# A change to a kernel

A Trainium2 kernel in raw Bass. Each change is traced through the code before it is run; then its result is given, and at the end why.

## The inputs

From the reference program:

~~~python
kernel_name = 'mk_seq_preln_d1_jaxref_r8_8e9254'
~~~

The reference program's inputs, by name, type and shape:

~~~text
L0_attn_hidden_states: float32 [16, 256, 256]
L0_attn_Wq: float32 [256, 256]
L0_attn_Wk: float32 [256, 256]
L0_attn_Wv: float32 [256, 256]
L0_attn_Wo: float32 [256, 256]
L0_attn_gamma: float32 [16]
L0_attn_beta: float32 [16]
L0_ffn_gate_w: float32 [64, 256]
L0_ffn_gate_up_proj: float32 [64, 256, 192]
L0_ffn_down_proj: float32 [64, 96, 256]
L0_ffn_shared_gate_w: float32 [192, 256]
L0_ffn_shared_up_w: float32 [192, 256]
L0_ffn_shared_down_w: float32 [256, 192]
~~~

## The kernel

This version passes the check below. Parts that the changes do not touch are left out, as marked.

~~~python
from contextlib import ExitStack
import numpy as np
import concourse.bass as bass
from concourse import mybir
F32, F16, BF16 = mybir.dt.float32, mybir.dt.float16, mybir.dt.bfloat16
I32, U32 = mybir.dt.int32, mybir.dt.uint32
ALU = mybir.AluOpType
ACT = mybir.ActivationFunctionType
AX = mybir.AxisListType.X
P = 128
NB, T, H = 16, 256, 256
NT = NB * T
HEADS, D = 16, 16
E, K, CAP = 64, 6, 64
I2 = 96
EPS = 1e-5
PAIRS = E // 2
ROW = H + E
ROWS = NT + P
U = 8
C_ID, C_BLK, C_TRI, C_ONE = 0, 128, 160, 288
C_DIAG, C_IOTA, C_P1, C_DUMP, C_HALF = 416, 432, 440, 441, 449
C_N = 453
def constants():
    c = np.zeros((P, C_N), np.float32)
    p = np.arange(P)
    c[:, C_ID:C_ID + P] = np.eye(P)
    for i in range(8):
        c[16 * i:16 * i + 16, C_BLK + i] = 1.0 / D
    c[:, C_TRI:C_TRI + P] = p[:, None] < p[None, :]
    c[:, C_ONE:C_ONE + P] = 1.0
    c[:, C_DIAG:C_DIAG + 16] = (p[:, None] // 8) == np.arange(16)
    c[:, C_IOTA:C_IOTA + 8] = np.arange(8)
    c[:, C_P1] = p + 1
    c[:, C_DUMP:C_DUMP + 8] = NT + 1 + (p[:, None] % 16) * 8 + np.arange(8)
    low = p < 64
    c[:, C_HALF] = low
    c[:, C_HALF + 1] = np.where(low, 0, NT + p)
    c[:, C_HALF + 2] = ~low
    c[:, C_HALF + 3] = np.where(low, NT + p, 0)
    return c
class Step:
    def __init__(self, n, parity):
        self.n, self.parity = n, parity
    def batch(self, offset):
        return self.n + offset, (self.parity + offset) % 2
def need(eng, sem, count):
    if isinstance(count, int) and count <= 0:
        return
    eng.wait_ge(sem, count)
def plain_wait(eng, ready, *counts):
    counts = [c for c in counts if not isinstance(c, int)]
    if counts:
        for c in counts:
            eng.to_reg(c)
        eng.wait_ge(ready, 1)
def block_kernel(nc, x, wq, wk, wv, wo, gamma, beta, wg, wgu, wdn, wsg, wsu, wsd, const, out):
    with ExitStack() as ctx:
        def sb(name, shape, dt=F32):
            return ctx.enter_context(nc.sbuf_tensor(name, shape, dt))
        sems = {}
        def sem(name):
            if name not in sems:
                sems[name] = ctx.enter_context(nc.semaphore(name))
            return sems[name]
        def dram(name, shape, dt=F32):
            return nc.dram_tensor(name, shape, dt, kind="Internal").ap()
        q_stack_d = [dram(f"q_stack_d{i}", (HEADS * 4 * D, T), F16) for i in range(2)]
        k_stack_d = [dram(f"k_stack_d{i}", (HEADS * 4 * D, T), F16) for i in range(2)]
        rows_d = dram("rows_d", (ROWS, ROW))
        acc_d = [dram(f"acc_d{i}", (ROWS, H)) for i in range(2)]
        table_d = dram("table_d", (E * CAP,))
        bank = [ctx.enter_context(nc.psum_tensor(f"bank{i}", [P, 512], F32)) for i in range(8)]
        S_BANK, O_BANK, G_BANK = bank[0:4], bank[4], bank[5:8]
        cst = sb("cst", [P, C_N])
        ident = cst[:, C_ID:C_ID + P]
# ... lines 77 to 79 left out
        x_all = sb("x_all", [P, 2 * NB, H])
# ... lines 81 to 116 left out
        a_sq = sb("a_sq", [P, 8, 384])
# ... lines 118 to 142 left out
        before = [sb(f"before{i}", [P, E], BF16) for i in range(2)]
        both = sb("both", [P, E], BF16)
# ... lines 145 to 156 left out
        tab_u = sb("tab_u", [P, 4, 8])
        tab_r = sb("tab_r", [PAIRS, P])
        slot_tok = sb("slot_tok", [P, PAIRS], U32)
        slot_a = sb("slot_a", [P, PAIRS], U32)
        slot_b = sb("slot_b", [P, PAIRS], U32)
        idx_g = sb("idx_g", [P, U], U32)
        idx_a = sb("idx_a", [P, U], U32)
        idx_b = sb("idx_b", [P, U], U32)
        zero = sb("zero", [P, ROW])
        w_gu = [sb(f"w_gu{i}", [P, 2, 2, 2 * I2]) for i in range(U)]
        w_dn = [sb(f"w_dn{i}", [I2, 2, H]) for i in range(U)]
        spare = a_sq[:].rearrange("p s m -> p (s m)")
        g_x = [spare[:, ROW * i:ROW * i + ROW] for i in range(4)]
        g_xt = [spare[:, 4 * ROW + H * i:4 * ROW + H * i + H].rearrange("p (c s) -> p c s", c=2) for i in range(2)]
        e_o = [spare[:, 4 * ROW + 2 * H + H * i:4 * ROW + 3 * H + H * i] for i in range(4)]
        e_th = [sb(f"e_th{i}", [P, I2]) for i in range(2)]
        e_t1 = [sb(f"e_t1{i}", [P, I2]) for i in range(2)]
        e_h = [sb(f"e_h{i}", [P, I2]) for i in range(2)]
        e_ht = [sb(f"e_ht{i}", [I2, P]) for i in range(2)]
        f_a = [x_all[:, 4 * i:4 * i + 4, :] for i in range(2)]
        f_b = [x_all[:, 8 + 4 * i:12 + 4 * i, :] for i in range(2)]
        x_d = x.rearrange("b (t p) h -> b p t h", p=P)
        out_d = out.rearrange("b (t p) h -> (b t) p h", p=P)
        rows_t = rows_d[0:NT, :].rearrange("(b t p) h -> b p t h", t=2, p=P)
        acc0_t = acc_d[0][0:NT, :].rearrange("(b t p) h -> b p t h", t=2, p=P)
        def pairs_of_blocks(ap):
            return ap.rearrange("p (s d) -> p s d", d=D)
        USES = ["xtr", "pos", "otr0", "otr1", "q", "k", "ontr", "var", "wo", "vtr", "v",
                "x2tr", "sg", "su", "gate", "so", "cmp0", "cmp1"]
        STAGE = {"xtr": 1, "q": 1, "k": 1, "var": 1, "vtr": 1, "v": 1, "otr0": -1, "otr1": -1, "ontr": -1,
                 "wo": -1, "x2tr": -2, "sg": -2, "su": -2, "gate": -2, "so": -2, "pos": -3, "cmp0": -3, "cmp1": -3}
        def g_bank(use):
            return G_BANK[USES.index(use) % 3]
        def active(s, offset):
            return not isinstance(s.n, int) or 0 <= s.n + offset < NB
        def bank_free(pe, s, use):
            i = USES.index(use)
            for back in range(1, 7):
                j = i - 3 * back
                prev, steps = USES[j % 18], (0 if j >= 0 else 1)
                b = s.n - steps + STAGE[prev]
                if isinstance(b, int) and not 0 <= b < NB:
                    continue
                pe.wait_ge(sem(prev + "_read"), b + 1)
                return
        block = ctx.enter_context(nc.Block())
        def pipeline(eng, body, first=-2):
            for n in range(first, 4):
                body(Step(n, n % 2))
            with eng.Fori(2, 6) as i:
                body(Step(2 * i, 0))
                body(Step(2 * i + 1, 1))
            for n in range(12, NB + 3):
                body(Step(n, n % 2))
        def load_expert(sp, pair, u):
            sp.dma_start(w_gu[u][:], wgu[bass.ds(2 * pair, 2)].rearrange("e (c p) m -> p e c m", p=P)).then_inc(sem(f"w_expert{u}"), 16)
            sp.dma_start(w_dn[u][:], wdn[bass.ds(2 * pair, 2)].rearrange("e p h -> p e h")).then_inc(sem(f"w_expert{u}"), 16)
        def load_sum(sp, j, u):
            for a, f in ((0, f_a), (1, f_b)):
                src = acc_d[a][0:NT, :].rearrange("(j t p) h -> j p t h", t=4, p=P)
                sp.dma_start(f[u], src[bass.ds(j, 1)].rearrange("o p t h -> p (o t) h")).then_inc(sem(f"sum_in{u}"), 16)
        def store_sum(sp, j, u):
            dst = out.rearrange("b (t p) h -> (b t) p h", p=P).rearrange("(j t) p h -> j p t h", t=4)
            sp.dma_start(dst[bass.ds(j, 1)].rearrange("o p t h -> p (o t) h"), f_a[u]).then_inc(sem("sum_out"), 16)
        @block.sync
        def _(sp):
            sp.dma_start(cst[:], const).then_inc(sem("const_in"), 16)
            sp.dma_start(gb[:, 0, :], gamma.rearrange("(o d) -> o d", o=1).to_broadcast([P, D])).then_inc(sem("w_in"), 16)
            sp.dma_start(gb[:, 1, :], beta.rearrange("(o d) -> o d", o=1).to_broadcast([P, D])).then_inc(sem("w_in"), 16)
# ... lines 226 to 228 left out
            for b in range(2):
                sp.dma_start(x_all[:, 2 * b:2 * b + 2, :], x_d[b]).then_inc(sem(f"x_in{b}"), 16)
            sp.dma_start(x_all[:, 4:6, :], x_d[2]).then_inc(sem("x_in"), 16)
            sp.dma_start(wo_s[:], wo.rearrange("(c p) m -> p c m", p=P)).then_inc(sem("w_in"), 16)
            for i, (w, m) in enumerate(((wsg, 192), (wsu, 192), (wg, 64))):
                sp.dma_start(s_raw[:, :, 192 * i:192 * i + m],
                             w.rearrange("(c p) m -> p c m", p=P)).then_inc(sem("w_in"), 16)
            sp.dma_start(wsd_s[:], wsd.rearrange("(m p) h -> p m h", p=I2)).then_inc(sem("w_in"), 16)
            sp.wait_ge(sem("zeroed"), 1)
            sp.dma_start(rows_d[NT:ROWS, :], zero[:]).then_inc(sem("zero_out"), 16)
            sp.dma_start(acc_d[0][NT:ROWS, :], zero[:, 0:H]).then_inc(sem("zero_out"), 16)
            for i in range(ROWS // P):
                sp.dma_start(acc_d[1][i * P:(i + 1) * P, :], zero[:, 0:H]).then_inc(sem("zero_out"), 16)
            for i in range(U):
                load_expert(sp, i, i)
            def body(s):
                if active(s, 3) and not (isinstance(s.n, int) and s.n < 0):
                    b, _p = s.batch(3)
                    sp.wait_ge(sem("x_in"), 16 * (s.n + 1))
                    sp.dma_start(x_all[:, bass.ds(2 * b, 2), :],
                                 x_d[bass.ds(b, 1)].rearrange("o p t h -> p (o t) h")).then_inc(sem("x_in"), 16)
                if active(s, -3):
                    b, p = s.batch(-3)
                    sp.wait_ge(sem("so_read"), b + 1)
                    sp.dma_start(acc0_t[bass.ds(b, 1)].rearrange("o p t h -> p (o t) h"), y[p][:]).then_inc(sem("y_out"), 16)
                    sp.wait_ge(sem("row"), b + 1)
                    sp.dma_start(rows_t[bass.ds(b, 1)].rearrange("o p t h -> p (o t) h"), row[p][:]).then_inc(sem("row_out"), 16)
                if active(s, 1):
                    b, p = s.batch(1)
                    plain_wait(sp, sem("ready"), 32 * (b - 1))
                    need(sp, sem("stack_in"), 32 * (b - 1))
                    for name, src, dst, order in (("q", q_hl, q_stack_d, (0, 0, 1, 1)), ("k", k_hl, k_stack_d, (0, 1, 0, 1))):
                        sp.wait_ge(sem(name + "_read"), b + 1)
                        for r, part in enumerate(order):
                            for c in range(2):
                                d4 = dst[p].rearrange("(h r d) t -> r h d t", h=HEADS, r=4)
                                sp.dma_start(d4[r, 8 * c:8 * c + 8], src[p][:, part, c, :]).then_inc(sem("stack_out"), 16)
                    sp.wait_ge(sem("stack_out"), 256 * (b + 1))
                    need(sp, sem("score7"), b - 1)
                    sp.dma_start(q_st[p][:], q_stack_d[p].rearrange("(g q) t -> q g t", q=P)).then_inc(sem("stack_in"), 16)
                    sp.dma_start(k_st[p][:], k_stack_d[p].rearrange("(g q) t -> q g t", q=P)).then_inc(sem("stack_in"), 16)
# ... lines 270 to 272 left out
            sp.wait_ge(sem("table_out"), 16)
            sp.dma_start(tab_r[:], table_d.rearrange("(g p) -> g p", p=P)).then_inc(sem("table_in"), 16)
            with sp.Fori(0, PAIRS // U - 1) as i:
                for u in range(U):
                    plain_wait(sp, sem("ready"), U * i + u + 1)
                    need(sp, sem("e_down"), U * i + u + 1)
                    load_expert(sp, U * i + U + u, u)
            sp.wait_ge(sem("added_a"), 16 * PAIRS)
            sp.wait_ge(sem("added_b"), 16 * PAIRS)
            load_sum(sp, 0, 0)
            load_sum(sp, 1, 1)
            with sp.Fori(0, 3) as i:
                for u in range(2):
                    sp.wait_ge(sem("summed"), 2 * i + u + 1)
                    store_sum(sp, 2 * i + u, u)
                    sp.wait_ge(sem("sum_out"), 16 * (2 * i + u + 1))
                    load_sum(sp, 2 * i + u + 2, u)
            for j in (6, 7):
                sp.wait_ge(sem("summed"), j + 1)
                store_sum(sp, j, j % 2)
            sp.wait_ge(sem("sum_out"), 128)
            sp.wait_ge(sem("zero_out"), 16 * (2 + ROWS // P))
        @block.tensor
        def _(pe):
            def split3(o, w, xx, first, last):
                pe.matmul(o, w[0], xx[0], start=first, stop=False)
                pe.matmul(o, w[1], xx[0], start=False, stop=False)
                return pe.matmul(o, w[0], xx[1], start=False, stop=last)
            def scores(s, g):
# ... lines 302 to 304 left out
                for h in range(4 * g, 4 * g + 4):
# ... lines 306 to 313 left out
                    if h % 2:
                        mm.then_inc(sem(f"score{h // 2}"), 1)
            def values(s, g):
                b, p = s.batch(0)
# ... lines 318 to 332 left out
            def transposes(s, use, src, after):
                bank_free(pe, s, use)
                pe.wait_ge(*after)
                o = g_bank(use)
                for c in range(2):
                    for t in range(2):
                        tr = pe.transpose(o[:, 256 * c + 128 * t:256 * c + 128 * t + 128], src[:, t, 128 * c:128 * c + 128], ident)
                tr.then_inc(sem(use), 1)
# ... lines 341 to 351 left out
            def body(s):
# ... lines 353 to 361 left out
                    pe.wait_ge(sem("before"), b + 1)
# ... lines 363 to 452 left out
                if active(s, -2):
# ... lines 454 to 456 left out
                    for t in range(2):
                        for m in range(2):
                            mm = pe.matmul(g_bank("so")[:, 256 * t:256 * t + 256], hs[:, m, 128 * t:128 * t + 128],
                                           wsd_s[:, m, :], start=m == 0, stop=m == 1)
                    mm.then_inc(sem("so"), 1)
                if active(s, -3):
                    b, p = s.batch(-3)
                    for half in range(2):
# ... lines 465 to 467 left out
                        for gr in range(2):
                            ex16 = slice(32 * half + 16 * gr, 32 * half + 16 * gr + 16)
                            for t in range(2):
                                mm = pe.matmul(g_bank(use)[:, 256 * gr:256 * gr + 256],
                                               hi_hot[:, t, ex16, :].rearrange("p e a -> p (e a)"),
                                               tok_hot[:, t, ex16, :, :].rearrange("p e w b -> p (e w b)"),
                                               start=t == 0, stop=t == 1)
                        mm.then_inc(sem(use), 1)
            pe.wait_ge(sem("const_in"), 16)
            pe.wait_ge(sem("w_ready"), 2)
            pe.wait_ge(sem("w_in"), 16 * 10)
            pipeline(pe, body)
            def gather_t(i, pair, u):
                pe.wait_ge(sem(f"gathered{u % 4}"), 16 * (2 * i + u // 4 + 1))
                need(pe, sem("g_xt"), pair - 1)
                o = bank[u % 2]
                for c in range(2):
                    tr = pe.transpose(o[:, 128 * c:128 * c + 128], g_x[u % 4][:, 128 * c:128 * c + 128], ident)
                tr.then_inc(sem("gtr"), 1)
            def gate_up(i, pair, u):
                pe.wait_ge(sem("g_xt"), pair + 1)
                pe.wait_ge(sem(f"w_expert{u}"), 32 * (i + 1))
                need(pe, sem("e_h"), pair - 1)
                o = bank[2 + u % 2]
                for c in range(2):
                    for e in range(2):
                        mm = pe.matmul(o[64 * e:64 * e + 64, 0:2 * I2], g_xt[u % 2][:, c, 64 * e:64 * e + 64], w_gu[u][:, e, c, :],
                                       start=c == 0, stop=c == 1, tile_position=(0, 64 * e), skip_group_check=True)
                mm.then_inc(sem("gu"), 1)
            def hidden_t(pair, u):
                pe.wait_ge(sem("e_h"), pair + 1)
                need(pe, sem("e_ht"), pair - 1)
                pe.transpose(bank[4 + u % 2][0:I2, 0:P], e_h[u % 2][:], ident).then_inc(sem("htr"), 1)
            def down(i, pair, u):
                pe.wait_ge(sem("e_ht"), pair + 1)
                pe.wait_ge(sem(f"w_expert{u}"), 32 * (i + 1))
                need(pe, sem("e_o"), pair - 1)
                o = bank[6 + u % 2]
                for e in range(2):
                    mm = pe.matmul(o[64 * e:64 * e + 64, 0:H], e_ht[u % 2][:, 64 * e:64 * e + 64], w_dn[u][:, e, :],
                                   start=True, stop=True, tile_position=(0, 64 * e), skip_group_check=True)
                mm.then_inc(sem("e_down"), 1)
            def experts(i):
                for u in range(U):
                    pair = U * i + u
                    gather_t(i, pair, u)
                    gate_up(i, pair, u)
                    hidden_t(pair, u)
                    down(i, pair, u)
            pe.wait_ge(sem("o_read1"), NB)
            pe.wait_ge(sem("cmp0_read"), NB)
            pe.wait_ge(sem("cmp1_read"), NB)
            pe.wait_ge(sem("pos_read"), NB)
            pe.wait_ge(sem("table_in"), 16)
            pe.transpose(bank[0][:, 0:PAIRS], tab_r[:], ident[0:PAIRS, 0:PAIRS]).then_inc(sem("table_t"), 1)
            pe.wait_ge(sem("slots"), 3)
            experts(0)
            with pe.Fori(1, PAIRS // U) as i:
                experts(i)
        @block.scalar
        def _(act):
            def squares(s, pair):
                b, p = s.batch(0)
                act.wait_ge(sem(f"score{pair}"), b + 1)
                need(act, sem(f"value{(pair // 2 - 2) % 4}"), b + 1 if pair >= 4 else b)
                for h in (2 * pair, 2 * pair + 1):
                    sq = act.activation(a_sq[:, h % 8, :], S_BANK[h % 4][:, 0:384], ACT.Square)
                sq.then_inc(sem(f"square{pair}"), 1)
            def out_copy(s, half):
                b, p = s.batch(0)
                act.wait_ge(sem(f"value{2 * half + 1}"), b + 1)
                if half == 0:
                    need(act, sem("otr1"), b)
                act.copy(o_t[:, 2 * half:2 * half + 2, :].rearrange("p g t -> p (g t)"), O_BANK[:]).then_inc(sem(f"o_read{half}"), 1)
            def flat(ap):
                return ap.rearrange("p c t -> p (c t)")
            def body(s):
# ... lines 545 to 581 left out
                if active(s, -2):
                    b, p = s.batch(-2)
                    act.wait_ge(sem("x2tr"), b + 1)
                    need(act, sem("gate"), b)
                    act.copy(flat(x2_hi[:]), g_bank("x2tr")[:]).then_inc(sem("x2_hi"), 1)
                    act.wait_ge(sem("sg"), b + 1)
                    need(act, sem("sg_read"), b)
                    act.activation(th[:], g_bank("sg")[0:I2, :], ACT.Tanh, scale=0.5).then_inc(sem("th"), 1)
                    act.wait_ge(sem("gneg"), b + 1)
                    need(act, sem("chosen"), b)
# ... lines 592 to 596 left out
                if active(s, 0):
                    out_copy(s, 1)
            act.wait_ge(sem("ready"), 1)
            pipeline(act, body)
            def experts(i):
                for u in range(U):
                    pair = U * i + u
                    act.wait_ge(sem("gtr"), pair + 1)
                    need(act, sem("gu"), pair - 1)
                    act.copy(g_xt[u % 2].rearrange("p c s -> p (c s)"), bank[u % 2][:, 0:256]).then_inc(sem("g_xt"), 1)
                    act.wait_ge(sem("gu"), pair + 1)
                    need(act, sem("e_t1"), pair - 1)
                    act.activation(e_th[u % 2][:], bank[2 + u % 2][:, 0:I2], ACT.Tanh, scale=0.5).then_inc(sem("e_th"), 1)
                    act.wait_ge(sem("htr"), pair + 1)
                    need(act, sem("e_down"), pair - 1)
                    act.copy(e_ht[u % 2][:], bank[4 + u % 2][0:I2, 0:P]).then_inc(sem("e_ht"), 1)
            experts(0)
            with act.Fori(1, PAIRS // U) as i:
                experts(i)
        @block.gpsimd
        def _(pool):
            pool.memset(zero[:], 0.0).then_inc(sem("zeroed"), 1)
            def masks(s, pair):
                b, p = s.batch(0)
                plain_wait(pool, sem("ready"), b + 1)
                need(pool, sem(f"square{pair}"), b + 1)
                h = 2 * pair % 8
                a = a_sq[:, h:h + 2, 0:2 * P]
                m = pool.affine_select(out=a, in_=a, pattern=[[0, 2], [0, 2], [1, P]], compare_op=ALU.is_ge, fill=0.0,
                                       base=0, channel_multiplier=-1)
                if pair % 2:
                    m.then_inc(sem(f"masked{pair // 2}"), 1)
            def body(s):
                if active(s, 2):
                    b, p = s.batch(2)
                    pool.wait_ge(sem("ve1"), b + 1)
                    need(pool, sem("xn"), b)
                    pool.tensor_tensor(rs1[:], ve1[:], mhalf[:], ALU.pow).then_inc(sem("rs1"), 1)
                if active(s, 0):
                    for pair in range(6):
                        masks(s, pair)
                if active(s, -1):
                    b, p = s.batch(-1)
                    pool.wait_ge(sem("ve2"), b + 1)
                    need(pool, sem("x2n"), b)
                    pool.tensor_tensor(rs2[:], ve2[:], mhalf[:], ALU.pow).then_inc(sem("rs2"), 1)
                if active(s, 0):
                    for pair in range(6, 8):
                        masks(s, pair)
            pool.wait_ge(sem("ready"), 1)
            pipeline(pool, body)
            pool.wait_ge(sem("slots"), 3)
            pool.wait_ge(sem("row_out"), 16 * NB)
            pool.wait_ge(sem("y_out"), 16 * NB)
            pool.wait_ge(sem("zero_out"), 16 * (2 + ROWS // P))
            def gather(pair, u, col):
                plain_wait(pool, sem("ready"), pair - 3)
                need(pool, sem("e_h"), pair - 3)
                need(pool, sem("gtr"), pair - 3)
                pool.indirect_dma_start(out=g_x[u % 4], out_offset=None, in_=rows_d[:, :],
                                        in_offset=bass.IndirectOffsetOnAxis(ap=col, axis=0)).then_inc(sem(f"gathered{u % 4}"), 16)
            def scatter(pair, u):
                plain_wait(pool, sem("ready"), pair + 1, 16 * pair)
                pool.wait_ge(sem("e_o"), pair + 1)
                for name, idx, dst in (("added_a", idx_a, acc_d[0]), ("added_b", idx_b, acc_d[1])):
                    plain_wait(pool, sem("ready"), 16 * pair)
                    need(pool, sem(name), 16 * pair)
                    pool.indirect_dma_start(out=dst[:, :], out_offset=bass.IndirectOffsetOnAxis(ap=idx[:, u:u + 1], axis=0),
                                            in_=e_o[u % 4], in_offset=None, compute_op=ALU.add).then_inc(sem(name), 16)
            def experts(i):
                if not isinstance(i, int):
                    pool.wait_ge(sem("added_a"), 16 * U * i)
                    pool.wait_ge(sem("added_b"), 16 * U * i)
                for j, (dst, src) in enumerate(((idx_g, slot_tok), (idx_a, slot_a), (idx_b, slot_b))):
                    pool.tensor_copy(dst[:], src[:, bass.ds(U * i, U)]).then_inc(sem("idx"), 1)
                pool.wait_ge(sem("idx"), 3 * i + 3)
                for u in range(3):
                    gather(U * i + u, u, idx_g[:, u:u + 1])
                for u in range(U):
                    if u + 3 < U:
                        gather(U * i + u + 3, u + 3, idx_g[:, u + 3:u + 4])
                    scatter(U * i + u, u)
            experts(0)
            with pool.Fori(1, PAIRS // U) as i:
                experts(i)
        @block.vector
        def _(dve):
            done = [0]
            def chain(ins):
                done[0] += 1
                ins.then_inc(sem("setup"), 1)
                dve.wait_ge(sem("setup"), done[0])
# ... lines 689 to 701 left out
            chain(dve.memset(b_mean[:], 0.0))
            dve.memset(b_c[:], 0.0).then_inc(sem("ready"), 1)
            dve.wait_ge(sem("ready"), 1)
            def ln1(b, p, x_pair):
# ... lines 706 to 708 left out
                plain_wait(dve, sem("ready"), b + 1)
# ... lines 710 to 716 left out
            def ln1_apply(b, p, x_pair):
                dve.wait_ge(sem("rs1"), b + 1)
                need(dve, sem("xtr"), b - 1)
                for t in range(2):
                    n = dve.tensor_scalar(xn[p][:, t, :], x_pair[:, t, :], mv1[:, t, 0:1], rs1[:, t:t + 1], ALU.subtract, ALU.mult)
                n.then_inc(sem("xn"), 1)
            def flat(ap):
                return ap.rearrange("p c t -> p (c t)")
# ... lines 725 to 731 left out
                dve.tensor_tensor(both[:], chosen[p][:, 0, :], chosen[p][:, 1, :], ALU.add).then_inc(sem("both"), 1)
                dve.wait_ge(sem("both"), b + 1)
                dve.tensor_tensor(before[1 - p][:], before[p][:], both[:], ALU.add).then_inc(sem("before"), 1)
# ... lines 735 to 755 left out
            def low_part(b, use, hi_sem, hi, lo, after_sem):
                dve.wait_ge(sem(hi_sem), b + 1)
                dve.tensor_tensor(lo, g_bank(use)[:], hi, ALU.subtract).then_inc(sem(after_sem), 1)
# ... lines 759 to 765 left out
                        plain_wait(dve, sem("ready"), 16 * (b - 1))
# ... lines 767 to 808 left out
                    plain_wait(dve, sem("ready"), b + 1)
# ... lines 810 to 813 left out
                    plain_wait(dve, sem("ready"), b + 1)
# ... lines 815 to 877 left out
                    plain_wait(dve, sem("ready"), b + 1)
# ... lines 879 to 886 left out
                    need(dve, sem("y_out"), 16 * (b - 1))
# ... lines 888 to 912 left out
            for hi, lo, raw in ((w_hi, w_lo, w_raw), (s_hi, s_lo, s_raw)):
                fl = lambda a: a[:].rearrange("p c m -> p (c m)")
                chain(dve.tensor_copy(fl(hi), fl(raw)))
                dve.tensor_tensor(fl(lo), fl(raw), fl(hi), ALU.subtract).then_inc(sem("w_ready"), 1)
            dve.wait_ge(sem("w_ready"), 2)
            dve.memset(both[:], 0.0).then_inc(sem("before"), 1)
# ... lines 919 to 927 left out
            chain(dve.tensor_tensor(tab_t[:], tab_t[:], tab_e[:], ALU.add))
            dve.tensor_scalar(tab_u[:], tab_t[:], -1.0, None, ALU.add).then_inc(sem("tab_u"), 1)
            dve.wait_ge(sem("table_t"), 1)
            dve.tensor_copy(slot_tok[:], bank[0][:, 0:PAIRS]).then_inc(sem("slots"), 1)
            for i, dst in enumerate((slot_a, slot_b)):
                dve.tensor_scalar(dst[:], bank[0][:, 0:PAIRS], cst[:, C_HALF + 2 * i:C_HALF + 2 * i + 1],
                                  cst[:, C_HALF + 2 * i + 1:C_HALF + 2 * i + 2], ALU.mult, ALU.add).then_inc(sem("slots"), 1)
            def experts(i):
                for u in range(U):
                    pair = U * i + u
                    dve.wait_ge(sem("e_th"), pair + 1)
                    gu = bank[2 + u % 2]
                    dve.scalar_tensor_tensor(e_t1[u % 2][:], e_th[u % 2][:], 1.0, gu[:, 0:I2], ALU.add, ALU.mult).then_inc(sem("e_t1"), 1)
                    dve.wait_ge(sem("e_t1"), pair + 1)
                    need(dve, sem("htr"), pair - 1)
                    dve.wait_ge(sem(f"gathered{u % 4}"), 16 * (2 * i + u // 4 + 1))
                    for e in range(2):
                        q = slice(64 * e, 64 * e + 64)
                        w = g_x[u % 4][q, bass.ds(H + 2 * U * i + 2 * u + e, 1)]
                        eh = dve.scalar_tensor_tensor(e_h[u % 2][q, :], e_t1[u % 2][q, :], w, gu[q, I2:2 * I2], ALU.mult, ALU.mult)
                    eh.then_inc(sem("e_h"), 1)
                    dve.wait_ge(sem("e_down"), pair + 1)
                    need(dve, sem("added_a"), 16 * (pair - 3))
                    need(dve, sem("added_b"), 16 * (pair - 3))
                    dve.tensor_copy(e_o[u % 4], bank[6 + u % 2][:, 0:H]).then_inc(sem("e_o"), 1)
            experts(0)
            with dve.Fori(1, PAIRS // U) as i:
                experts(i)
            def add(j, jj, u):
                dve.wait_ge(sem(f"sum_in{u}"), 32 * (jj + 1))
                fl = lambda a: a.rearrange("p t h -> p (t h)")
                dve.tensor_tensor(fl(f_a[u]), fl(f_a[u]), fl(f_b[u]), ALU.add).then_inc(sem("summed"), 1)
            with dve.Fori(0, 4) as i:
                for u in range(2):
                    add(2 * i + u, i, u)
IN_NAMES = ("x", "wq", "wk", "wv", "wo", "gamma", "beta", "wg", "wgu", "wdn", "wsg", "wsu", "wsd", "const")
def kernel(L0_attn_hidden_states, L0_attn_Wq, L0_attn_Wk, L0_attn_Wv, L0_attn_Wo, L0_attn_gamma, L0_attn_beta,
           L0_ffn_gate_w, L0_ffn_gate_up_proj, L0_ffn_down_proj, L0_ffn_shared_gate_w, L0_ffn_shared_up_w,
           L0_ffn_shared_down_w):
    import numpy as _np
    import concourse.bacc as _bacc
    from concourse import mybir as _mybir
    from concourse.bass_utils import run_bass_kernel_spmd as _run
    laid = (L0_attn_hidden_states, L0_attn_Wq.T, L0_attn_Wk.T, L0_attn_Wv.T, L0_attn_Wo.T, L0_attn_gamma, L0_attn_beta,
            L0_ffn_gate_w.T, L0_ffn_gate_up_proj, L0_ffn_down_proj, L0_ffn_shared_gate_w.T, L0_ffn_shared_up_w.T,
            L0_ffn_shared_down_w.T, constants())
    nc = _bacc.Bacc("TRN2", target_bir_lowering=False, num_devices=1)
    arrays, args = {}, []
    for name, a in zip(IN_NAMES, laid):
        a = _np.ascontiguousarray(a)
        arrays[f"in_{name}"] = a
        args.append(nc.dram_tensor(f"in_{name}", a.shape, _mybir.dt.from_np(a.dtype), kind="ExternalInput").ap())
    out = nc.dram_tensor("out_x", (NB, T, H), _mybir.dt.from_np(_np.dtype("float32")), kind="ExternalOutput").ap()
    block_kernel(nc, *args, out)
    got = _run(nc, [arrays], core_ids=[0])
    return got.results[0]["out_x"]
~~~

## The check

Each version is built for the chip and then run in the instruction-level simulator with its race detector on. The run must end, and the outputs must be finite and agree with the reference within bounds. A version can fail by a data race, a semaphore race, a deadlock, NaN or inf, wrong values, a read of memory that it has not written, or a refusal by the build. The simulator fills memory that was never written with NaN and refuses most reads of bytes that still belong to an earlier tile.

## Change 1, to the kernel above

~~~diff
--- before.py
+++ after.py
@@ -20,7 +20,7 @@
 U = 8
 C_ID, C_BLK, C_TRI, C_ONE = 0, 128, 160, 288
 C_DIAG, C_IOTA, C_P1, C_DUMP, C_HALF = 416, 432, 440, 441, 449
-C_N = 453
+C_N = 451
 def constants():
     c = np.zeros((P, C_N), np.float32)
     p = np.arange(P)
@@ -35,9 +35,7 @@
     c[:, C_DUMP:C_DUMP + 8] = NT + 1 + (p[:, None] % 16) * 8 + np.arange(8)
     low = p < 64
     c[:, C_HALF] = low
-    c[:, C_HALF + 1] = np.where(low, 0, NT + p)
-    c[:, C_HALF + 2] = ~low
-    c[:, C_HALF + 3] = np.where(low, NT + p, 0)
+    c[:, C_HALF + 1] = ~low
     return c
 class Step:
     def __init__(self, n, parity):
@@ -68,7 +66,6 @@
         q_stack_d = [dram(f"q_stack_d{i}", (HEADS * 4 * D, T), F16) for i in range(2)]
         k_stack_d = [dram(f"k_stack_d{i}", (HEADS * 4 * D, T), F16) for i in range(2)]
         rows_d = dram("rows_d", (ROWS, ROW))
-        acc_d = [dram(f"acc_d{i}", (ROWS, H)) for i in range(2)]
         table_d = dram("table_d", (E * CAP,))
         bank = [ctx.enter_context(nc.psum_tensor(f"bank{i}", [P, 512], F32)) for i in range(8)]
         S_BANK, O_BANK, G_BANK = bank[0:4], bank[4], bank[5:8]
@@ -157,28 +154,28 @@
         tab_u = sb("tab_u", [P, 4, 8])
         tab_r = sb("tab_r", [PAIRS, P])
         slot_tok = sb("slot_tok", [P, PAIRS], U32)
-        slot_a = sb("slot_a", [P, PAIRS], U32)
-        slot_b = sb("slot_b", [P, PAIRS], U32)
+        slot_f = sb("slot_f", [P, PAIRS])
         idx_g = sb("idx_g", [P, U], U32)
-        idx_a = sb("idx_a", [P, U], U32)
-        idx_b = sb("idx_b", [P, U], U32)
+        idx_s = sb("idx_s", [P, U], U32)
+        twice = sb("twice", [P, U])
+        picked = [sb(f"picked{i}", [PAIRS, P]) for i in range(2)]
         zero = sb("zero", [P, ROW])
         w_gu = [sb(f"w_gu{i}", [P, 2, 2, 2 * I2]) for i in range(U)]
         w_dn = [sb(f"w_dn{i}", [I2, 2, H]) for i in range(U)]
-        spare = a_sq[:].rearrange("p s m -> p (s m)")
-        g_x = [spare[:, ROW * i:ROW * i + ROW] for i in range(4)]
-        g_xt = [spare[:, 4 * ROW + H * i:4 * ROW + H * i + H].rearrange("p (c s) -> p c s", c=2) for i in range(2)]
-        e_o = [spare[:, 4 * ROW + 2 * H + H * i:4 * ROW + 3 * H + H * i] for i in range(4)]
+        spare = x_all[:].rearrange("p s m -> p (s m)")
+        g_x = [spare[:, ROW * i:ROW * i + ROW] for i in range(U)]
+        e_0 = U * ROW
+        g_xt = [spare[:, e_0 + H * i:e_0 + H * i + H].rearrange("p (c s) -> p c s", c=2) for i in range(2)]
+        e_o = [spare[:, e_0 + 2 * H + H * i:e_0 + 3 * H + H * i] for i in range(4)]
+        same = [spare[:, e_0 + 6 * H + H * i:e_0 + 7 * H + H * i].rearrange("p (e s) -> p e s", e=2) for i in range(4)]
         e_th = [sb(f"e_th{i}", [P, I2]) for i in range(2)]
         e_t1 = [sb(f"e_t1{i}", [P, I2]) for i in range(2)]
         e_h = [sb(f"e_h{i}", [P, I2]) for i in range(2)]
-        e_ht = [sb(f"e_ht{i}", [I2, P]) for i in range(2)]
-        f_a = [x_all[:, 4 * i:4 * i + 4, :] for i in range(2)]
-        f_b = [x_all[:, 8 + 4 * i:12 + 4 * i, :] for i in range(2)]
+        e_ht = [spare[0:I2, e_0 + 10 * H + H * i:e_0 + 11 * H + H * i].rearrange("p (e s) -> p e s", e=2) for i in range(2)]
         x_d = x.rearrange("b (t p) h -> b p t h", p=P)
-        out_d = out.rearrange("b (t p) h -> (b t) p h", p=P)
+        out_t = out.rearrange("b (t p) h -> b p t h", p=P)
+        out_rows = out.rearrange("b t h -> (b t) h")
         rows_t = rows_d[0:NT, :].rearrange("(b t p) h -> b p t h", t=2, p=P)
-        acc0_t = acc_d[0][0:NT, :].rearrange("(b t p) h -> b p t h", t=2, p=P)
         def pairs_of_blocks(ap):
             return ap.rearrange("p (s d) -> p s d", d=D)
         USES = ["xtr", "pos", "otr0", "otr1", "q", "k", "ontr", "var", "wo", "vtr", "v",
@@ -211,13 +208,19 @@
         def load_expert(sp, pair, u):
             sp.dma_start(w_gu[u][:], wgu[bass.ds(2 * pair, 2)].rearrange("e (c p) m -> p e c m", p=P)).then_inc(sem(f"w_expert{u}"), 16)
             sp.dma_start(w_dn[u][:], wdn[bass.ds(2 * pair, 2)].rearrange("e p h -> p e h")).then_inc(sem(f"w_expert{u}"), 16)
-        def load_sum(sp, j, u):
-            for a, f in ((0, f_a), (1, f_b)):
-                src = acc_d[a][0:NT, :].rearrange("(j t p) h -> j p t h", t=4, p=P)
-                sp.dma_start(f[u], src[bass.ds(j, 1)].rearrange("o p t h -> p (o t) h")).then_inc(sem(f"sum_in{u}"), 16)
-        def store_sum(sp, j, u):
-            dst = out.rearrange("b (t p) h -> (b t) p h", p=P).rearrange("(j t) p h -> j p t h", t=4)
-            sp.dma_start(dst[bass.ds(j, 1)].rearrange("o p t h -> p (o t) h"), f_a[u]).then_inc(sem("sum_out"), 16)
+        def behind(i, u, lag):
+            i, u = (i, u - lag) if u >= lag else (i - 1, u - lag + U)
+            if isinstance(i, int) and not 0 <= i < PAIRS // U:
+                return None
+            return U * i + u, u, i
+        def expert_steps(eng, step, lag):
+            for u in range(U):
+                step(0, u)
+            with eng.Fori(1, PAIRS // U) as i:
+                for u in range(U):
+                    step(i, u)
+            for u in range(lag):
+                step(PAIRS // U, u)
         @block.sync
         def _(sp):
             sp.dma_start(cst[:], const).then_inc(sem("const_in"), 16)
@@ -236,9 +239,6 @@
             sp.dma_start(wsd_s[:], wsd.rearrange("(m p) h -> p m h", p=I2)).then_inc(sem("w_in"), 16)
             sp.wait_ge(sem("zeroed"), 1)
             sp.dma_start(rows_d[NT:ROWS, :], zero[:]).then_inc(sem("zero_out"), 16)
-            sp.dma_start(acc_d[0][NT:ROWS, :], zero[:, 0:H]).then_inc(sem("zero_out"), 16)
-            for i in range(ROWS // P):
-                sp.dma_start(acc_d[1][i * P:(i + 1) * P, :], zero[:, 0:H]).then_inc(sem("zero_out"), 16)
             for i in range(U):
                 load_expert(sp, i, i)
             def body(s):
@@ -250,7 +250,7 @@
                 if active(s, -3):
                     b, p = s.batch(-3)
                     sp.wait_ge(sem("so_read"), b + 1)
-                    sp.dma_start(acc0_t[bass.ds(b, 1)].rearrange("o p t h -> p (o t) h"), y[p][:]).then_inc(sem("y_out"), 16)
+                    sp.dma_start(out_t[bass.ds(b, 1)].rearrange("o p t h -> p (o t) h"), y[p][:]).then_inc(sem("y_out"), 16)
                     sp.wait_ge(sem("row"), b + 1)
                     sp.dma_start(rows_t[bass.ds(b, 1)].rearrange("o p t h -> p (o t) h"), row[p][:]).then_inc(sem("row_out"), 16)
                 if active(s, 1):
@@ -277,21 +277,7 @@
                     plain_wait(sp, sem("ready"), U * i + u + 1)
                     need(sp, sem("e_down"), U * i + u + 1)
                     load_expert(sp, U * i + U + u, u)
-            sp.wait_ge(sem("added_a"), 16 * PAIRS)
-            sp.wait_ge(sem("added_b"), 16 * PAIRS)
-            load_sum(sp, 0, 0)
-            load_sum(sp, 1, 1)
-            with sp.Fori(0, 3) as i:
-                for u in range(2):
-                    sp.wait_ge(sem("summed"), 2 * i + u + 1)
-                    store_sum(sp, 2 * i + u, u)
-                    sp.wait_ge(sem("sum_out"), 16 * (2 * i + u + 1))
-                    load_sum(sp, 2 * i + u + 2, u)
-            for j in (6, 7):
-                sp.wait_ge(sem("summed"), j + 1)
-                store_sum(sp, j, j % 2)
-            sp.wait_ge(sem("sum_out"), 128)
-            sp.wait_ge(sem("zero_out"), 16 * (2 + ROWS // P))
+            sp.wait_ge(sem("added"), 16 * PAIRS)
         @block.tensor
         def _(pe):
             def split3(o, w, xx, first, last):
@@ -477,14 +463,19 @@
             pe.wait_ge(sem("w_ready"), 2)
             pe.wait_ge(sem("w_in"), 16 * 10)
             pipeline(pe, body)
-            def gather_t(i, pair, u):
+            def gather_t(pair, u, i):
                 pe.wait_ge(sem(f"gathered{u % 4}"), 16 * (2 * i + u // 4 + 1))
                 need(pe, sem("g_xt"), pair - 1)
                 o = bank[u % 2]
                 for c in range(2):
-                    tr = pe.transpose(o[:, 128 * c:128 * c + 128], g_x[u % 4][:, 128 * c:128 * c + 128], ident)
+                    tr = pe.transpose(o[:, 128 * c:128 * c + 128], g_x[u][:, 128 * c:128 * c + 128], ident)
                 tr.then_inc(sem("gtr"), 1)
-            def gate_up(i, pair, u):
+            def tokens(pair, u, i):
+                need(pe, sem("same"), pair - 1)
+                pe.wait_ge(sem("picked"), pair + 1)
+                pe.matmul(bank[u % 2][:, 256:384], cst[0:PAIRS, C_ONE:C_ONE + P], picked[u % 2][:],
+                          start=True, stop=True).then_inc(sem("tokens"), 1)
+            def gate_up(pair, u, i):
                 pe.wait_ge(sem("g_xt"), pair + 1)
                 pe.wait_ge(sem(f"w_expert{u}"), 32 * (i + 1))
                 need(pe, sem("e_h"), pair - 1)
@@ -494,36 +485,31 @@
                         mm = pe.matmul(o[64 * e:64 * e + 64, 0:2 * I2], g_xt[u % 2][:, c, 64 * e:64 * e + 64], w_gu[u][:, e, c, :],
                                        start=c == 0, stop=c == 1, tile_position=(0, 64 * e), skip_group_check=True)
                 mm.then_inc(sem("gu"), 1)
-            def hidden_t(pair, u):
+            def hidden_t(pair, u, i):
                 pe.wait_ge(sem("e_h"), pair + 1)
+                pe.wait_ge(sem("same"), pair + 1)
                 need(pe, sem("e_ht"), pair - 1)
-                pe.transpose(bank[4 + u % 2][0:I2, 0:P], e_h[u % 2][:], ident).then_inc(sem("htr"), 1)
-            def down(i, pair, u):
+                pe.matmul(bank[4 + u % 2][0:I2, 0:2 * P], e_h[u % 2][:], same[u % 4].rearrange("p e s -> p (e s)"),
+                          start=True, stop=True).then_inc(sem("htr"), 1)
+            def down(pair, u, i):
                 pe.wait_ge(sem("e_ht"), pair + 1)
-                pe.wait_ge(sem(f"w_expert{u}"), 32 * (i + 1))
                 need(pe, sem("e_o"), pair - 1)
-                o = bank[6 + u % 2]
                 for e in range(2):
-                    mm = pe.matmul(o[64 * e:64 * e + 64, 0:H], e_ht[u % 2][:, 64 * e:64 * e + 64], w_dn[u][:, e, :],
-                                   start=True, stop=True, tile_position=(0, 64 * e), skip_group_check=True)
+                    mm = pe.matmul(bank[6 + u % 2][:, 0:H], e_ht[u % 2][:, e, :], w_dn[u][:, e, :], start=e == 0, stop=e == 1)
                 mm.then_inc(sem("e_down"), 1)
-            def experts(i):
-                for u in range(U):
-                    pair = U * i + u
-                    gather_t(i, pair, u)
-                    gate_up(i, pair, u)
-                    hidden_t(pair, u)
-                    down(i, pair, u)
+            def expert_step(i, u):
+                for stage, lag in ((gather_t, 0), (tokens, 1), (gate_up, 1), (hidden_t, 2), (down, 3)):
+                    at = behind(i, u, lag)
+                    if at:
+                        stage(*at)
             pe.wait_ge(sem("o_read1"), NB)
             pe.wait_ge(sem("cmp0_read"), NB)
             pe.wait_ge(sem("cmp1_read"), NB)
             pe.wait_ge(sem("pos_read"), NB)
             pe.wait_ge(sem("table_in"), 16)
             pe.transpose(bank[0][:, 0:PAIRS], tab_r[:], ident[0:PAIRS, 0:PAIRS]).then_inc(sem("table_t"), 1)
-            pe.wait_ge(sem("slots"), 3)
-            experts(0)
-            with pe.Fori(1, PAIRS // U) as i:
-                experts(i)
+            pe.wait_ge(sem("slots"), 2)
+            expert_steps(pe, expert_step, 3)
         @block.scalar
         def _(act):
             def squares(s, pair):
@@ -598,21 +584,28 @@
                     out_copy(s, 1)
             act.wait_ge(sem("ready"), 1)
             pipeline(act, body)
-            def experts(i):
-                for u in range(U):
-                    pair = U * i + u
-                    act.wait_ge(sem("gtr"), pair + 1)
-                    need(act, sem("gu"), pair - 1)
-                    act.copy(g_xt[u % 2].rearrange("p c s -> p (c s)"), bank[u % 2][:, 0:256]).then_inc(sem("g_xt"), 1)
-                    act.wait_ge(sem("gu"), pair + 1)
-                    need(act, sem("e_t1"), pair - 1)
-                    act.activation(e_th[u % 2][:], bank[2 + u % 2][:, 0:I2], ACT.Tanh, scale=0.5).then_inc(sem("e_th"), 1)
-                    act.wait_ge(sem("htr"), pair + 1)
-                    need(act, sem("e_down"), pair - 1)
-                    act.copy(e_ht[u % 2][:], bank[4 + u % 2][0:I2, 0:P]).then_inc(sem("e_ht"), 1)
-            experts(0)
-            with act.Fori(1, PAIRS // U) as i:
-                experts(i)
+            def gathered_copy(pair, u, i):
+                act.wait_ge(sem("gtr"), pair + 1)
+                need(act, sem("gu"), pair - 1)
+                act.copy(g_xt[u % 2].rearrange("p c s -> p (c s)"), bank[u % 2][:, 0:256]).then_inc(sem("g_xt"), 1)
+            def gate_tanh(pair, u, i):
+                act.wait_ge(sem("gu"), pair + 1)
+                need(act, sem("e_t1"), pair - 1)
+                act.activation(e_th[u % 2][:], bank[2 + u % 2][:, 0:I2], ACT.Tanh, scale=0.5).then_inc(sem("e_th"), 1)
+            def hidden_copy(pair, u, i):
+                act.wait_ge(sem("htr"), pair + 1)
+                need(act, sem("e_down"), pair - 1)
+                act.copy(e_ht[u % 2].rearrange("p e s -> p (e s)"), bank[4 + u % 2][0:I2, 0:2 * P]).then_inc(sem("e_ht"), 1)
+            def output_copy(pair, u, i):
+                act.wait_ge(sem("e_down"), pair + 1)
+                need(act, sem("added"), 16 * (pair - 3))
+                act.copy(e_o[u % 4], bank[6 + u % 2][:, 0:H]).then_inc(sem("e_o"), 1)
+            def expert_step(i, u):
+                for stage, lag in ((output_copy, 3), (hidden_copy, 2), (gate_tanh, 1), (gathered_copy, 0)):
+                    at = behind(i, u, lag)
+                    if at:
+                        stage(*at)
+            expert_steps(act, expert_step, 3)
         @block.gpsimd
         def _(pool):
             pool.memset(zero[:], 0.0).then_inc(sem("zeroed"), 1)
@@ -645,40 +638,35 @@
                         masks(s, pair)
             pool.wait_ge(sem("ready"), 1)
             pipeline(pool, body)
-            pool.wait_ge(sem("slots"), 3)
+            pool.wait_ge(sem("slots"), 2)
             pool.wait_ge(sem("row_out"), 16 * NB)
             pool.wait_ge(sem("y_out"), 16 * NB)
-            pool.wait_ge(sem("zero_out"), 16 * (2 + ROWS // P))
-            def gather(pair, u, col):
-                plain_wait(pool, sem("ready"), pair - 3)
-                need(pool, sem("e_h"), pair - 3)
-                need(pool, sem("gtr"), pair - 3)
-                pool.indirect_dma_start(out=g_x[u % 4], out_offset=None, in_=rows_d[:, :],
-                                        in_offset=bass.IndirectOffsetOnAxis(ap=col, axis=0)).then_inc(sem(f"gathered{u % 4}"), 16)
-            def scatter(pair, u):
+            pool.wait_ge(sem("zero_out"), 16)
+            AHEAD = 6
+            def gather(pair, u, i):
+                need(pool, sem("e_h"), pair - U + 1)
+                need(pool, sem(f"gathered{u % 4}"), 16 * (2 * i + u // 4))
+                pool.tensor_copy(idx_g[:, u:u + 1], slot_tok[:, bass.ds(pair, 1)]).then_inc(sem("idx"), 1)
+                plain_wait(pool, sem("ready"), pair + 1)
+                pool.wait_ge(sem("idx"), pair + 1)
+                pool.indirect_dma_start(out=g_x[u], out_offset=None, in_=rows_d[:, :],
+                                        in_offset=bass.IndirectOffsetOnAxis(ap=idx_g[:, u:u + 1], axis=0)).then_inc(sem(f"gathered{u % 4}"), 16)
+            def scatter(pair, u, i):
                 plain_wait(pool, sem("ready"), pair + 1, 16 * pair)
+                pool.wait_ge(sem("idx_s"), pair + 1)
                 pool.wait_ge(sem("e_o"), pair + 1)
-                for name, idx, dst in (("added_a", idx_a, acc_d[0]), ("added_b", idx_b, acc_d[1])):
-                    plain_wait(pool, sem("ready"), 16 * pair)
-                    need(pool, sem(name), 16 * pair)
-                    pool.indirect_dma_start(out=dst[:, :], out_offset=bass.IndirectOffsetOnAxis(ap=idx[:, u:u + 1], axis=0),
-                                            in_=e_o[u % 4], in_offset=None, compute_op=ALU.add).then_inc(sem(name), 16)
-            def experts(i):
-                if not isinstance(i, int):
-                    pool.wait_ge(sem("added_a"), 16 * U * i)
-                    pool.wait_ge(sem("added_b"), 16 * U * i)
-                for j, (dst, src) in enumerate(((idx_g, slot_tok), (idx_a, slot_a), (idx_b, slot_b))):
-                    pool.tensor_copy(dst[:], src[:, bass.ds(U * i, U)]).then_inc(sem("idx"), 1)
-                pool.wait_ge(sem("idx"), 3 * i + 3)
-                for u in range(3):
-                    gather(U * i + u, u, idx_g[:, u:u + 1])
-                for u in range(U):
-                    if u + 3 < U:
-                        gather(U * i + u + 3, u + 3, idx_g[:, u + 3:u + 4])
-                    scatter(U * i + u, u)
-            experts(0)
-            with pool.Fori(1, PAIRS // U) as i:
-                experts(i)
+                need(pool, sem("added"), 16 * pair)
+                pool.indirect_dma_start(out=out_rows, out_offset=bass.IndirectOffsetOnAxis(ap=idx_s[:, u:u + 1], axis=0),
+                                        in_=e_o[u % 4], in_offset=None, compute_op=ALU.add,
+                                        bounds_check=NT - 1, oob_is_err=False).then_inc(sem("added"), 16)
+            def expert_step(i, u):
+                at = behind(i, u, AHEAD)
+                if at:
+                    scatter(*at)
+                at = behind(i, u, 0)
+                if at:
+                    gather(*at)
+            expert_steps(pool, expert_step, AHEAD)
         @block.vector
         def _(dve):
             done = [0]
@@ -929,37 +917,43 @@
             dve.tensor_scalar(tab_u[:], tab_t[:], -1.0, None, ALU.add).then_inc(sem("tab_u"), 1)
             dve.wait_ge(sem("table_t"), 1)
             dve.tensor_copy(slot_tok[:], bank[0][:, 0:PAIRS]).then_inc(sem("slots"), 1)
-            for i, dst in enumerate((slot_a, slot_b)):
-                dve.tensor_scalar(dst[:], bank[0][:, 0:PAIRS], cst[:, C_HALF + 2 * i:C_HALF + 2 * i + 1],
-                                  cst[:, C_HALF + 2 * i + 1:C_HALF + 2 * i + 2], ALU.mult, ALU.add).then_inc(sem("slots"), 1)
-            def experts(i):
-                for u in range(U):
-                    pair = U * i + u
-                    dve.wait_ge(sem("e_th"), pair + 1)
-                    gu = bank[2 + u % 2]
-                    dve.scalar_tensor_tensor(e_t1[u % 2][:], e_th[u % 2][:], 1.0, gu[:, 0:I2], ALU.add, ALU.mult).then_inc(sem("e_t1"), 1)
-                    dve.wait_ge(sem("e_t1"), pair + 1)
-                    need(dve, sem("htr"), pair - 1)
-                    dve.wait_ge(sem(f"gathered{u % 4}"), 16 * (2 * i + u // 4 + 1))
-                    for e in range(2):
-                        q = slice(64 * e, 64 * e + 64)
-                        w = g_x[u % 4][q, bass.ds(H + 2 * U * i + 2 * u + e, 1)]
-                        eh = dve.scalar_tensor_tensor(e_h[u % 2][q, :], e_t1[u % 2][q, :], w, gu[q, I2:2 * I2], ALU.mult, ALU.mult)
-                    eh.then_inc(sem("e_h"), 1)
-                    dve.wait_ge(sem("e_down"), pair + 1)
-                    need(dve, sem("added_a"), 16 * (pair - 3))
-                    need(dve, sem("added_b"), 16 * (pair - 3))
-                    dve.tensor_copy(e_o[u % 4], bank[6 + u % 2][:, 0:H]).then_inc(sem("e_o"), 1)
-            experts(0)
-            with dve.Fori(1, PAIRS // U) as i:
-                experts(i)
-            def add(j, jj, u):
-                dve.wait_ge(sem(f"sum_in{u}"), 32 * (jj + 1))
-                fl = lambda a: a.rearrange("p t h -> p (t h)")
-                dve.tensor_tensor(fl(f_a[u]), fl(f_a[u]), fl(f_b[u]), ALU.add).then_inc(sem("summed"), 1)
-            with dve.Fori(0, 4) as i:
-                for u in range(2):
-                    add(2 * i + u, i, u)
+            dve.tensor_copy(slot_f[:], bank[0][:, 0:PAIRS]).then_inc(sem("slots"), 1)
+            dve.wait_ge(sem("slots"), 2)
+            def pick(pair, u, i):
+                need(dve, sem("tokens"), pair - 1)
+                dve.tensor_scalar(picked[u % 2][:], tab_r[:], ident[0:PAIRS, bass.ds(pair, 1)], None, ALU.mult).then_inc(sem("picked"), 1)
+            def equal_slots(pair, u, i):
+                dve.wait_ge(sem("tokens"), pair + 1)
+                need(dve, sem("htr"), pair - 3)
+                for e in range(2):
+                    half = cst[:, C_HALF + e:C_HALF + e + 1]
+                    eq = dve.tensor_scalar(same[u % 4][:, e, :], bank[u % 2][:, 256:384], slot_f[:, bass.ds(pair, 1)], half,
+                                           ALU.is_equal, ALU.mult)
+                eq.then_inc(sem("same"), 1)
+                dve.wait_ge(sem("same"), pair + 1)
+                dve.tensor_reduce(twice[:, u:u + 1], same[u % 4][:, 1, 0:64], AX, ALU.max).then_inc(sem("twice"), 1)
+                dve.wait_ge(sem("twice"), pair + 1)
+                need(dve, sem("added"), 16 * (pair - U + 1))
+                dve.scalar_tensor_tensor(idx_s[:, u:u + 1], twice[:, u:u + 1], float(2 * NT), slot_f[:, bass.ds(pair, 1)],
+                                         ALU.mult, ALU.add).then_inc(sem("idx_s"), 1)
+            def hidden(pair, u, i):
+                dve.wait_ge(sem("e_th"), pair + 1)
+                gu = bank[2 + u % 2]
+                dve.scalar_tensor_tensor(e_t1[u % 2][:], e_th[u % 2][:], 1.0, gu[:, 0:I2], ALU.add, ALU.mult).then_inc(sem("e_t1"), 1)
+                dve.wait_ge(sem("e_t1"), pair + 1)
+                need(dve, sem("htr"), pair - 1)
+                dve.wait_ge(sem(f"gathered{u % 4}"), 16 * (2 * i + u // 4 + 1))
+                for e in range(2):
+                    q = slice(64 * e, 64 * e + 64)
+                    w = g_x[u][q, bass.ds(H + 2 * pair + e, 1)]
+                    eh = dve.scalar_tensor_tensor(e_h[u % 2][q, :], e_t1[u % 2][q, :], w, gu[q, I2:2 * I2], ALU.mult, ALU.mult)
+                eh.then_inc(sem("e_h"), 1)
+            def expert_step(i, u):
+                for stage, lag in ((pick, 0), (hidden, 1), (equal_slots, 1)):
+                    at = behind(i, u, lag)
+                    if at:
+                        stage(*at)
+            expert_steps(dve, expert_step, 1)
 IN_NAMES = ("x", "wq", "wk", "wv", "wo", "gamma", "beta", "wg", "wgu", "wdn", "wsg", "wsu", "wsd", "const")
 def kernel(L0_attn_hidden_states, L0_attn_Wq, L0_attn_Wk, L0_attn_Wv, L0_attn_Wo, L0_attn_gamma, L0_attn_beta,
            L0_ffn_gate_w, L0_ffn_gate_up_proj, L0_ffn_down_proj, L0_ffn_shared_gate_w, L0_ffn_shared_up_w,
~~~

### Trace

1. Hunks in order.
- `C_N`, `constants`: `C_HALF` shrinks to two masks, `low` and `~low`.
- `acc_d` is removed.
- Buffers: `slot_f`, `idx_s`, `twice`, `picked` are new; `spare` moves from `a_sq` to `x_all`, holding eight `g_x`, `g_xt`, `e_o`, `same`, `e_ht`; `out_t`, `out_rows` are new views.
- `behind` and `expert_steps` replace `load_sum` and `store_sum`.
- SP: no `acc_d` zeroing, `y` goes to `out_t`, the tail is one wait on `added`.
- PE: new `tokens` writes `bank[u % 2][:, 256:384]`; `hidden_t` multiplies by `same` in banks 4/5; `down` accumulates two matmuls in banks 6/7; lags 0, 1, 1, 2, 3; `slots` 2.
- ACT: stages with lags 3, 2, 1, 0; `output_copy` moves here from DVE.
- Pool: `gather` with new waits, one `scatter` onto `out_rows`, lag 6; `idx`, `idx_s`, `added`.
- DVE: `pick`, `equal_slots`, `hidden`; semaphores `picked`, `tokens`, `same`, `twice`.

2. Does `spare` fit? `x_all` has 32 × 256 = 8192 columns. `e_0` = 8 × 320 = 2560; `g_xt` 2560–3072, `e_o` 3072–4096, `same` 4096–5120, `e_ht` 5120–5632. The ranges are disjoint and inside the tensor. The last readers of `x_all` in the attention phase lie in lines left out.

3. Loop indices. `behind(i, u, lag)` returns pair 8i + u − lag. At (0, 0), lag 1 gives i = −1 and `None`; at (1, 0) it gives pair 7, u = 7, i = 0; at (4, 0) lag 0 gives `None` and lag 1 gives pair 31. With m = 8i + u, step m runs:
- PE: `gather_t(m)`, `tokens(m-1)`, `gate_up(m-1)`, `hidden_t(m-2)`, `down(m-3)`.
- ACT: `output_copy(m-3)`, `hidden_copy(m-2)`, `gate_tanh(m-1)`, `gathered_copy(m)`.
- DVE: `pick(m)`, `hidden(m-1)`, `equal_slots(m-1)`.
- Pool: `scatter(m-6)`, `gather(m)`.
The tails of 3, 3, 1 and 6 steps reach pair 31 in every stage.

4. Can the waits cycle? Each wait names a stage of an earlier step or an earlier position in the same step. `gather(m)` needs `e_h` ≥ m − 7 and `scatter(m-7)` ahead of it, which needs PE step m − 4. `output_copy(m-3)` needs `down(m-3)`, the end of PE step m, and `added` ≥ 16(m − 6), Pool step m − 1. PE step m needs `g_xt` ≥ m, `e_h` ≥ m − 1, `same` ≥ m − 1, `e_ht` ≥ m − 2, all from step m − 1. `hidden(m-1)` needs `gate_tanh(m-1)`, which ACT reaches after PE step m ends. The weight reload for pair p + 8 needs only `e_down` ≥ p + 1. No cycle forms, and `added` ends at 16 × 32 = `16 * PAIRS`.

5. Are the counts unambiguous? `gathered0` serves pairs 0, 4, 8, … with targets 16, 32, 48. `gather(4)` first waits `16 * (2 * i + u // 4)` = 16, so one DMA is in flight per semaphore. `added` is serialised by `need(pool, sem("added"), 16 * pair)`. `down` loses its `w_expert` wait, but `gate_up(pair)` waited on the same `32 * (i + 1)` two steps earlier on PE, which covers `w_dn`.

6. Banks 0 and 1 now have a second use. Accesses to `bank[p % 2]`:
- `gather_t(p)` writes 0:256 on PE, after `gathered` and `g_xt` ≥ p − 1.
- `gathered_copy(p)` reads 0:256 on ACT, after `gtr` ≥ p + 1 and `gu` ≥ p − 1; it increments `g_xt` to p + 1.
- `tokens(p)` writes 256:384 on PE, after `same` ≥ p − 1 and `picked` ≥ p + 1.
- `equal_slots(p)` reads 256:384 on DVE, after `tokens` ≥ p + 1.
All cover 128 partitions. The Trainium skill, PSUM — Partial Sum Buffer, states that two engines on one bank and quadrant collide even at disjoint columns, so guarding goes by bank.

Is `tokens(p)` ordered against `gathered_copy(p)`? For pair 0, PE step 1 runs `gather_t(1)`, whose `need(pe, sem("g_xt"), 0)` is skipped, then `tokens(0)`, whose `same` wait is −1 and skipped, and `picked` ≥ 1 comes from `pick(0)`, which follows only `slots`. The wait `g_xt` ≥ 1 stands in `gate_up(0)`, after the `tokens` matmul. In the other direction `gathered_copy(0)` waits only on `gtr` ≥ 1. For pair 12, step 13 waits `g_xt` ≥ 12, the copy of pair 11; `same` ≥ 11 and `picked` ≥ 13 derive from DVE step 11, which saw `gate_tanh(10)`, no later ACT work. Pair 31 sees `g_xt` ≥ 31 from `gate_up(30)`, one short of 32. The PE write of columns 256:384 and the ACT read of 0:256 are unordered on every pair.

7. Is `gather_t(p+2)` ordered against `equal_slots(p)`? Before `gather_t(2)` writes bank 0, PE has waited `g_xt` ≥ 1 and `gathered2`; `tokens(0)` had no `same` wait. The wait `same` ≥ 1 comes in `hidden_t(0)`, later in step 2. `equal_slots(0)` sits behind `hidden(0)`, which needs `e_th` ≥ 1, so it runs while PE is free to start step 2, the gathers running ahead. A PE write and a DVE read of bank 0 are again unordered.

8. ACT against DVE on that bank: `equal_slots(p)` follows `hidden(p)`, hence `e_th`, `gu` and `g_xt` ≥ p + 1, so `gathered_copy(p)` is complete. `gathered_copy(p+2)` follows `output_copy(p-1)` at the end of PE step p + 2, which includes `same` ≥ p + 1. Both hold from p = 1; for p = 0 `hidden_copy(0)` supplies it through `htr` ≥ 1.

9. Other banks. Banks 2/3: `gate_up` waits `e_h` ≥ pair − 1. Banks 4/5: `hidden_t` waits `e_ht` ≥ pair − 1. Banks 6/7: `down` waits `e_o` ≥ pair − 1, and its group of two has one `start`. Each previous reader is covered by a wait.

10. SBUF reuse. `picked[u % 2]` is guarded by `tokens` ≥ pair − 1, `same[u % 4]` by `htr` ≥ pair − 3, `idx_s` by `added` ≥ 16(pair − 7), `e_o` by `added` ≥ 16(pair − 3). `g_x[u]` is guarded by `e_h` ≥ pair − 7, which follows `gtr` through `g_xt`, `gu`, `e_th`, so the dropped `gtr` wait is covered. `idx_g[:, u]` was read by the gather of pair − 8, complete before the gather of pair − 4 was issued. `tab_r` reaches DVE through `table_in` and `table_t`; `slot_f` is written before `slots` ≥ 2.

11. Values. `tokens` yields `tab_r[pair, s]` on every partition, so `same[:, e, s]` marks slots with the same token, masked by half. Both matmuls of `down` then sum the two experts per token. `twice` is 1 on upper-half partitions whose token is also in the lower half, adding 8192 to the index, beyond `NT - 1`; dump slots ≥ 4096 drop too. Indices kept are unique. Operands are fp32, shapes [32,128]×[32,128] and [128,96]×[128,256], with one PSUM input per DVE instruction. The Trainium skill does not say how `bounds_check` behaves.

12. Weighing. No printed line gives a refusal, deadlock or wrong value. Steps 6 and 7 leave two unordered pairs of engines on banks 0 and 1, at disjoint columns, structurally present from pair 0. The first met should be `tokens(0)` against `gathered_copy(0)`. A byte-level detector would miss them; the check counts bank conflicts, so a data race is the forecast.

Verdict before the run: it fails with a data race (chance of passing: 22 in 100).

### Result

The version failed with a data race.

~~~text
PsumBankConflict: PSUM bank conflict (core 0): PE WRITE(bank0) and the earlier Activation READ(bank0) both use PSUM bank 0, partitions 0-31, and nothing orders them: the earlier instruction is Activation instruction #465 and engine PE is only synchronized with Activation instructions through #464.
Prior Instruction I-4077 : ACT TensorCopy wait:S[gtr]>=1 out=[dt.float32@x_all_set+2560:[[8192, 128], [1, 256]]] in=[dt.float32@bank0_set:[[512, 128], [1, 256]]]  update:S[g_xt]++1
Current Instruction I-3025 :  PE Matmult wait:S[picked]>=1 out=[dt.float32@bank0_set+256:[[512, 128], [1, 128]]] in=[dt.float32@picked0_set:[[128, 32], [1, 128]], dt.float32@cst_set+288:[[451, 32], [1, 128]]] start_tensor_calc=True stop_tensor_calc=True tile_size=(32, 128) tile_position=(0, 0)  update:S[tokens]++1
~~~

## Trying a fix

Step 6 found it: the message's PE Matmult is `tokens(0)` with `picked` ≥ 1, and Activation instruction #465 is `gathered_copy(0)` on bank0. `tokens` must wait for `g_xt`. Step 7's pair is the same slip, so `gather_t` must wait for `same`.

~~~diff
--- before.py
+++ after.py
@@ -465,4 +465,5 @@
             pipeline(pe, body)
             def gather_t(pair, u, i):
+                need(pe, sem("same"), pair - 1)
                 pe.wait_ge(sem(f"gathered{u % 4}"), 16 * (2 * i + u // 4 + 1))
                 need(pe, sem("g_xt"), pair - 1)
@@ -472,4 +473,5 @@
                 tr.then_inc(sem("gtr"), 1)
             def tokens(pair, u, i):
+                pe.wait_ge(sem("g_xt"), pair + 1)
                 need(pe, sem("same"), pair - 1)
                 pe.wait_ge(sem("picked"), pair + 1)
~~~

Each bank now passes in turn from `gather_t` to `gathered_copy`, `tokens`, `equal_slots` and the next `gather_t`. Copy p belongs to ACT step p and `tokens(p)` to PE step p + 1; `gather_t(p)` needs `equal_slots(p-2)` from DVE step p - 1, so neither wait closes a cycle. What remains is a second fault hidden behind the first, such as an `x_all` reader in left-out lines or the handling of `bounds_check`. These are less likely than a pass. Chance of passing: 82 in 100.

The patched version passed the check.

The pass confirms that with both waits in place the reported conflict is gone; the patched version was not run on a chip. The `same` wait in `gather_t` was not tested alone. This cures the fault and gives up the overlap of `tokens` with `gathered_copy` of the same pair. Another place is the stage tuple of PE's `expert_step`: `tokens` after `gate_up`, which already waits for `g_xt`, with the `same` wait still needed in `gather_t`.

## Why change 1 failed

The deciding rule is in the message and in the Trainium skill, PSUM — Partial Sum Buffer, which agree: two engines in one bank and quadrant collide even at disjoint columns. A chip would be harmed when the two overlap, with status 1004 and mostly wrong read data. In the original kernel `gather_t` was the expert loop's only writer of banks 0 and 1, held by `need(pe, sem("g_xt"), pair - 1)`.

The trace in hindsight. Step 6 decided it, naming the reported pair. Step 4 says "`scatter(m-7)` ahead of it, which needs PE step m − 4"; the last scatter before `gather(m)` is `scatter(m-6)`, needing PE step m − 3, still without a cycle. Step 6 has `picked` ≥ 13 "derive from DVE step 11"; `pick(12)` opens DVE step 12, and the finding stands.

Step 7's conflict, `gather_t(p+2)` against `equal_slots(p)`, follows from the code, but no run reported it; the patched version orders it by the `same` wait. Step 2 rested on left-out readers of `x_all`, step 11 on assumed `bounds_check` behaviour; the patched version's pass settles both for the simulator only.

To carry over. When a change puts a new matmul output into free columns of a PSUM bank already in use, check for every other engine's access to that bank and quadrant that a wait orders it against the new write and the new read. Note whether that wait stands before or after the matmul in PE program order.
